# A change to a kernel

A Trainium2 kernel in Tile. Each change is traced through the code before it is run; then its result is given, and at the end why.

## The inputs

From the reference program:

~~~python
kernel_name = 'mk_cond_seq_d1_seqx_r2_4bd396'
~~~

The reference program's inputs, by name, type and shape:

~~~text
x: float32 [8, 1024, 512]
cond_1024: float32 [8, 512]
L0_cond_Wqkv: float32 [512, 1536]
L0_cond_Wproj: float32 [512, 512]
L0_cond_bproj: float32 [512]
L0_cond_W1: float32 [512, 2048]
L0_cond_b1: float32 [2048]
L0_cond_W2: float32 [2048, 512]
L0_cond_b2: float32 [512]
L0_cond_g1: float32 [512]
L0_cond_be1: float32 [512]
L0_cond_g2: float32 [512]
L0_cond_be2: float32 [512]
L0_cond_Wada: float32 [512, 3072]
L0_cond_bada: float32 [3072]
~~~

## The kernel

This version passes the check below. Parts that the changes do not touch are left out, as marked.

~~~python
from contextlib import ExitStack
import concourse.bass as bass
import concourse.tile as tile
from concourse import mybir
from concourse.bass import ts
from concourse.masks import make_causal_mask, make_identity
from concourse._compat import with_exitstack
F32 = mybir.dt.float32
BF16 = mybir.dt.bfloat16
AF = mybir.ActivationFunctionType
ALU = mybir.AluOpType
AX = mybir.AxisListType
PSUM = bass.MemoryType.PSUM
H = 16
EPS = 1e-5
MASKED = -1e30
# ... lines 17 to 36 left out
):
    nc = tc.nc
    B, T, D = x.shape
    HD = W1.shape[1]
    P = 128
    hd = D // H
    scale = float(hd) ** -0.5
    TB = 512
    NTT = TB // P
    NHALF = T // TB
    NC = D // P
    NF = HD // P
    HPG = P // hd
    NMOD = 6 * NC
    NQ = HD // D
    HB = D // 2
    RING = 9
    const = ctx.enter_context(tc.tile_pool(name="const", bufs=1))
    wp = ctx.enter_context(tc.tile_pool(name="wp", bufs=RING))
    kvp = ctx.enter_context(tc.tile_pool(name="kvp", bufs=3))
    act = ctx.enter_context(tc.tile_pool(name="act", bufs=2))
    xrp = ctx.enter_context(tc.tile_pool(name="xrp", bufs=1))
    pp = ctx.enter_context(tc.tile_pool(name="pp", bufs=1))
    rowp = ctx.enter_context(tc.tile_pool(name="rowp", bufs=1))
    tmp = ctx.enter_context(tc.tile_pool(name="tmp", bufs=2))
    small = ctx.enter_context(tc.tile_pool(name="small", bufs=2))
    kept = ctx.enter_context(tc.tile_pool(name="kept", bufs=1, space=bass.MemoryType.DRAM))
    ps_st = ctx.enter_context(tc.tile_pool(name="ps_st", bufs=1, space=PSUM))
    ps_po = ctx.enter_context(tc.tile_pool(name="ps_po", bufs=1, space=PSUM))
    ps_l = ctx.enter_context(tc.tile_pool(name="ps_l", bufs=1, space=PSUM))
    ctx.enter_context(tc.manual_schedule())
    blocks = [(b, h) for b in range(B) for h in range(NHALF)]
    NB = len(blocks)
    now = {"PE": 0.0, "DVE": 0.0, "ACT": 0.0, "POOL": 0.0}
    written, left = {}, {}
    shape = [None]
# ... lines 73 to 76 left out
    table = [None]
    spent = [0.0]
    def due(reads=(), writes=()):
        t = 0.0
        for k in reads:
            t = max(t, written.get(k, 0.0))
# ... lines 83 to 85 left out
    def note(engine, ns, reads=(), writes=(), port=False):
        start = max(now[engine], due(reads, writes))
        if port:
            start = max([start] + [b for a, b in pool_spans if a <= start < b])
        end = start + ns
        now[engine] = end
        if engine == "POOL":
            pool_spans.append((start, end))
            del pool_spans[:-16]
        for k in reads:
            left[k] = max(left.get(k, 0.0), end + SYNC)
        for k in writes:
            written[k] = end + SYNC
        return end
    def note_pe(ns, form, reads=(), writes=()):
        now["PE"] = max(now["PE"], due(reads, writes))
        if shape[0] != form:
            shape[0] = form
            now["PE"] += SWITCH
        note("PE", ns, reads)
        spent[0] += ns
        for k in writes:
            written[k] = now["PE"] + PIPE
    def note_act(ns, func, reads=(), writes=()):
        if func is not None and table[0] != func:
# ... lines 111 to 116 stand in the diff
    margin = [1500]
    def either(out, a, b, op, reads, writes):
        n = 1
        for d in out.shape[1:]:
            n *= d
        on_dve, on_pool = 60 + 1.24 * n, 120 + 2.28 * n
        t = due(reads, writes)
        if max(now["DVE"], t) + on_dve + margin[0] < max(now["POOL"], t) + on_pool:
            nc.vector.tensor_tensor(out, a, b, op)
            note("DVE", on_dve, reads, writes, port=True)
        else:
            nc.gpsimd.tensor_tensor(out, a, b, op)
            note("POOL", on_pool, reads, writes)
    banks = [ps_l.tile([P, TB], F32, tag=f"l{i}", name=f"bank_{i}") for i in range(3)]
    live = [False] * len(banks)
# ... lines 132 to 142 left out
    def copy_out(dst, bank, src, writes=(), last=True):
        key = ("l", bank)
        if sooner([key], writes, 690, 585) == "DVE":
            nc.vector.tensor_copy(dst, src)
            note("DVE", 690, [key], writes)
        else:
            nc.scalar.copy(dst, src)
            note_act(585, None, [key], writes)
        live[bank] = not last
    def combine_out(out, bank, src, other, reads=(), writes=(), op=ALU.add, last=True):
        nc.vector.tensor_tensor(out, src, other, op)
        note("DVE", 690, [("l", bank), *reads], writes)
        live[bank] = not last
    def matmul(ps, lhsT, rhs, start, stop, reads=(), bank=None):
        for j in range(HPG):
            r = slice(j * hd, (j + 1) * hd)
            nc.tensor.matmul(
                ps[r, :], lhsT[:, r], rhs, start=start, stop=stop, skip_group_check=True
            )
        n = 1
        for d in rhs.shape[1:]:
            n *= d
        note_pe(2 * COLUMN * n, "columns", reads, [] if bank is None else [("l", bank)])
# ... lines 166 to 185 left out
    for w in range(1, NB):
        n = w - 1
        m = mlp_steps(n)
        even = blocks[n][1] == 0
        rows_a = [("rows", blocks[n][0], "a")] if even else []
        rows_m = [("rows", blocks[n][0], "m")] if even else []
        own = m[:1] + ([("load_xa", w + 2)] if w + 2 < NB else []) + m[1:3]
        own += [("norm_a", w + 2)] if w + 2 < NB else []
        if w == NB - 1:
# ... lines 195 to 197 left out
        else:
# ... lines 199 to 202 left out
            at = [("at", w + 2)] if w + 2 < NB else []
            if blocks[w][1] == 0:
# ... lines 205 to 210 left out
    n = NB - 1
    plan[NB] = [("load_xr", n), late[0], ("beside", late[1]), ("proj", n), ("mt", n)] + mlp_steps(n)
    kept_sums = {}
    column_source = {"k": (Wqkv, 1), "q": (Wqkv, 0), "v": (Wqkv, 2)}
    def source_of(step):
        kind = step[0]
        if kind == "u":
            return W1, step[-1]
        return column_source[kind]
    ORDER = ("A11", "A12", "S2", "S1", "S3", "S4", "A22")
    DOWN_ORDER = (("A11", "S1"), ("S4", "A12"), ("S2",), ("S3", "A22"))
# ... lines 222 to 228 stand in the diff
        kind = step[0]
        if kind == "mod":
            return [(Wada, step[1], kh, fh) for kh, fh in RAW]
        if kind == "gates":
            return [(Wada, GATES[step[1]][0], kh, fh) for kh, fh in RAW]
        if kind == "beside":
            return pieces_of(step[1])
# ... lines 236 to 243 left out
        if kind == "sums":
            return [(*source_of(step[1:]), kh, fh) for kh, fh in RAW]
        if raw_step(step):
            return []
        if kind in ("k", "q", "v", "u"):
# ... lines 249 to 251 left out
    order = [at for w in range(-1, NB + 1) for step in plan[w] for at in pieces_of(step)]
# ... lines 253 to 256 left out
        parts = sum(8 * MM * len(DOWN_ORDER[step[2]]) for step in plan[w] if step[0] == "d")
        return parts + sum(costs.get(step[0], 0) for step in plan[w])
    ring, used, taken = [], set(), [0]
    def fetch():
        while len(ring) < len(order) and (len(ring) < RING or len(ring) - RING in used):
# ... lines 262 to 266 left out
            w = wp.tile([P, D], F32, tag="w", name=f"w_{i}")
            if len(at) == 4:
                nc.sync.dma_start(w.rearrange("p (k n) -> p k n", n=HB), quarter(*at))
# ... lines 270 to 273 left out
            ring.append(w)
# ... lines 275 to 279 left out
        fetch()
        assert len(ring) > i
        return ring[i]
    def release(*indices):
        used.update(indices)
        fetch()
    def halves(i):
# ... lines 287 to 293 stand in the diff
    for v, n in vecs:
# ... lines 295 to 301 stand in the diff
        for t in range(NTT):
            xt = pool.tile([P, D], F32, tag=tag, name=f"{tag}_{n}_{t}", bufs=NTT)
            nc.sync.dma_start(xt, x[b, h * TB + t * P : h * TB + (t + 1) * P, :])
            tiles.append(xt)
        return tiles
    x_pre = {0: load_x(0, tmp, "hat")}
# ... lines 308 to 331 stand in the diff
    condT = const.tile([P, NC, B], F32, tag="condT", name="condT")
    nc.vector.tensor_copy(condT, pc)
    pcols = banks[1][:, :n_rows]
    nc.tensor.transpose(pcols, rows, ident[:n_rows, :n_rows])
    cols = const.tile([P, n_rows], F32, tag="cols", name="cols")
    nc.vector.tensor_copy(cols, pcols)
    modT = const.tile([P, NMOD, B], F32, tag="modT", name="modT")
    def modulation(i):
        at = take(4)
        part = {kf: halves(j) for kf, j in zip(RAW, at)}
        yield [], [BANK]
        bank = lin_bank()
        pm = banks[bank][:, : NC * B].rearrange("p (c b) -> p c b", b=B)
        for c in range(NC):
            for k in range(NC):
                w = part[k // 2, c // 2][:, k % 2, ts(c % 2, P)]
                matmul(pm[:, c, :], w, condT[:, k, :], k == 0, k == NC - 1, bank=bank)
                note("PE", 90)
                yield [], []
        release(*at)
        combine_out(
            modT[:, ts(i, NC), :],
            bank,
            pm,
            cols[:, O_BADA + i * NC : O_BADA + (i + 1) * NC].unsqueeze(2).to_broadcast([P, NC, B]),
        )
    def half(i, size):
        return slice(i * size, (i + 1) * size)
    def spread(o):
        return cols[:, o : o + NC].unsqueeze(2).to_broadcast([P, NC, B])
    def norm_columns(name, shift_at, gain_at, o_g, o_b):
        gain = const.tile([P, NC, B], F32, tag=f"gain{name}", name=f"gain{name}")
        shift = const.tile([P, NC, B], F32, tag=f"shift{name}", name=f"shift{name}")
        one_plus = small.tile([P, NC, B], F32, tag="onep", name=f"onep{name}")
        nc.vector.tensor_scalar(one_plus, modT[:, ts(gain_at, NC), :], 1.0, None, ALU.add)
        nc.vector.tensor_tensor(gain, one_plus, spread(o_g), ALU.mult)
        nc.vector.tensor_tensor(shift, one_plus, spread(o_b), ALU.mult)
        nc.vector.tensor_tensor(shift, shift, modT[:, ts(shift_at, NC), :], ALU.add)
        return gain, shift
    columns_of = {}
    gate_rows = {}
    kept_rows = {}
    def gates(kind):
        i, bias = GATES[kind]
# ... lines 376 to 384 stand in the diff
        for fh in range(2):
            for k in range(NC):
                if fh + k:
                    yield [], []
                nc.tensor.matmul(
                    ps[:, half(fh, HB)], condT[:, k, :], part[k // 2, fh][:, k % 2, :],
                    start=fh + k == 0, stop=k == NC - 1, skip_group_check=True,
                )
# ... lines 393 to 405 stand in the diff
    jobs = []
    def add_job(job, reads, first=False):
        at = sum(1 for other in jobs if other[2]) if first else len(jobs)
        jobs.insert(at, (job, reads, first))
    def run_jobs(everything=False):
        while jobs and (
            everything or (now["DVE"] <= now["PE"] and due(jobs[0][1]) <= now["PE"])
# ... lines 413 to 415 left out
    def run_pool_jobs(everything=False):
        while pool_jobs and (
            everything or (now["POOL"] <= now["PE"] and due(pool_jobs[0][1]) <= now["PE"])
# ... lines 419 to 422 left out
    def excursion(job, reads, first=False):
        if alone[0]:
            job()
        else:
            excursions.insert(0 if first else len(excursions), (job, reads))
    def run_excursions(limit=None):
        n = len(excursions) if limit is None else min(limit, len(excursions))
# ... lines 430 to 437 left out
    def normalize(tiles, key, sources):
        for t in range(NTT):
            written["hat", key, t] = NEVER
        mv = small.tile([P, NTT, 2], F32, tag="mv", name=f"mv_{key}")
        rstd = small.tile([P, NTT], F32, tag="rstd", name=f"rstd_{key}")
        offset = small.tile([P, NTT], F32, tag="offset", name=f"offset_{key}")
        got = []
        def statistics(t):
            st = small.tile([P, nc.vector.BN_STATS_DIM], F32, tag="st", name=f"st_{key}_{t}")
            nc.vector.bn_stats(st, tiles[t])
            nc.vector.bn_aggr(mv[:, t, :], st)
            note("DVE", 850, [sources[t]], [("mv", key)])
            if t == NTT - 1:
# ... lines 451 to 459 stand in the diff
            for t, xt in enumerate(tiles):
                xh = xt
                if key[0] == "m":
                    xh = tmp.tile([P, D], F32, tag="hat", name=f"xh_{key}_{t}", bufs=NTT)
                if key == "a0" and t % 2:
                    nc.vector.tensor_scalar(
                        xh, xt, rstd[:, t : t + 1], offset[:, t : t + 1], ALU.mult, ALU.add
                    )
                    note("DVE", 700, [("rstd", key)], [("hat", key, t)])
                else:
                    nc.scalar.activation(
                        xh, xt, AF.Identity, bias=offset[:, t : t + 1], scale=rstd[:, t : t + 1]
                    )
                    note_act(800, None, [("rstd", key)], [("hat", key, t)])
                got.append(xh)
            hats[key] = got
        for t in range(NTT):
            add_job(lambda t=t: statistics(t), [sources[t]], key[0] == "m")
    def normalize_tile(xt, key, t, source):
        mv = small.tile([P, 2], F32, tag="mv1", name=f"mv_{key}_{t}")
        rstd = small.tile([P, 1], F32, tag="rstd1", name=f"rstd_{key}_{t}")
        offset = small.tile([P, 1], F32, tag="offset1", name=f"offset_{key}_{t}")
        st = small.tile([P, nc.vector.BN_STATS_DIM], F32, tag="st", name=f"st_{key}_{t}")
# ... lines 483 to 493 stand in the diff
            nc.scalar.activation(xh, xt, AF.Identity, bias=offset, scale=rstd)
            note_act(800, None, [("rstd", key, t)], [("hat", key, t)])
            hats.setdefault(key, []).append(xh)
        return apply
    def modulated(key, gain, shift, b, guards):
        for t in ("B11", "B21", "B22", "T1", "T2", "T3", "T4"):
            written[key, t] = NEVER
        yield [("hat", key, 0), *guards], [BANK]
        got = hats.pop(key)
        xm = act.tile([P, NC, TB], F32, tag="xm", name=f"xm_{key}")
        sums = act.tile([P, 3, 2, HB], F32, tag="t", name=f"t_{key}")
        one, two = slice(0, 2), slice(2, 4)
        left_half, right_half = slice(0, HB), slice(HB, TB)
        part = {
# ... lines 508 to 515 left out
        xm_of[key] = part
        at = {t: (key, t) for t in part}
        for c in range(NC):
# ... lines 519 to 521 left out
            for t in range(NTT):
                if t:
                    yield [("hat", key, t)], []
                nc.tensor.transpose(banks[bank][:, ts(t, P)], got[t][:, ts(c, P)], ident)
                note_pe(TR, "whole", [("hat", key, t)], [("l", bank)])
            writes = [at["B11"], at["T1"]] if c < 2 else [at["B21"], at["B22"]]
            if sooner([("l", bank)], writes, 770, 780) == "DVE":
                nc.vector.tensor_scalar(
                    xm[:, c, :], banks[bank], gain[:, c, b : b + 1], shift[:, c, b : b + 1],
                    ALU.mult, ALU.add,
                )
                note("DVE", 770, [("l", bank)], writes)
            else:
                nc.scalar.activation(
                    xm[:, c, :], banks[bank], AF.Identity,
                    bias=shift[:, c, b : b + 1], scale=gain[:, c, b : b + 1],
# ... lines 538 to 549 left out
        bank = lin_bank()
# ... lines 551 to 555 left out
    qTs, kTs, vs = {}, {}, {}
# ... lines 557 to 562 left out
        at = kept.tile([P, D], F32, tag=f"kept_{LABEL[id(w)]}_{i}_{a}", name=f"kept_{LABEL[id(w)]}_{i}_{a}")
        kept_sums[id(w), i, a] = at
        nc.sync.dma_start(at, piece)
    def weight_sums(step, part):
        w, i = source_of(step)
        stage = act.tile([P, NC, TB], F32, tag="hT", name=f"sums_{step[0]}_{i}", bufs=NQ)
        got = {"A11": part[0, 0], "A12": part[1, 0], "A21": part[0, 1], "A22": part[1, 1]}
        for j, (out, a, b, op) in enumerate(SUMS):
            got[out] = stage[:, j, :].rearrange("p (k n) -> p k n", n=HB)
            nc.gpsimd.tensor_tensor(got[out], got[a], got[b], op)
            keys = [("sums", *step, x) for x in (a, b)]
# ... lines 574 to 578 left out
    def preparation():
        todo = [(w, i) for w in (W1, W2) for i in range(NQ)]
        loaded = []
        def load(w, i):
            stage = act.tile([P, NC, TB], F32, tag="hT", name=f"prep_{LABEL[id(w)]}_{i}", bufs=NQ)
            got = {}
# ... lines 585 to 590 left out
        while loaded:
            if todo:
                load(*todo.pop(0))
            w, i, got, ready = loaded.pop(0)
            if (w is W2, i) == (True, 0):
                written["prepared up"] = 0.0
            for out, a, b, op, name in IN_PLACE:
                yield ready
                keys = [("prep", w is W2, i, a), ("prep", w is W2, i, b)]
# ... lines 600 to 614 left out
    def sum_weights(step):
        at = take(4)
        part = {kf: halves(j) for kf, j in zip(RAW, at)}
# ... lines 618 to 621 left out
    def strassen(step, x, dest, target, row, done):
# ... lines 623 to 631 left out
        def product(a, t, bank=None):
            start = bank is None
            reads = [(x, t)] + ([("sums", *step, a)] if raw and a[0] == "S" else [])
            for i in range(2):
                for k in range(2):
# ... lines 637 to 645 left out
                    first, second = w[a][:, k, :], xm_of[x][t][:, k, :]
# ... lines 647 to 656 left out
        def partial(kind):
            return tmp.tile([P, 2, HB], F32, tag=kind, name=f"{kind}_{name}", bufs=1)
# ... lines 659 to 661 left out
        copy_out(p1, a, blocks_of(a), [k1], last=False)
        before = tail_key[0]
# ... lines 664 to 670 left out
        u2 = partial("u2")
# ... lines 672 to 677 left out
        combine_out(u4, c, blocks_of(c), u2, [k2], [k4], last=False)
        d = yield from product("S3", "T3")
        combine_out(dest(1, 1), d, blocks_of(d), u4, [k4], [target], last=False)
        key = ("tail", *step)
# ... lines 682 to 690 left out
        written[key] = NEVER
# ... lines 692 to 721 left out
    residual, stored = {}, {}
    y_count, y_keys = [0], {}
    def y_key(kind, new=False):
        if kind not in y_keys or new:
# ... lines 726 to 729 left out
    def add_to(xt, other, reads, writes, op=ALU.add):
        either(xt, xt, other, op, [*reads, *writes], writes)
    def project_out(n):
        at = take(NC)
# ... lines 734 to 767 left out
                following = normalize_tile(xt, f"m{n}", t, ("xr", n, t))
# ... lines 769 to 778 left out
            normalize(tiles, f"m{n}", [("xr", n, t) for t in range(NTT)])
# ... lines 780 to 807 left out
    def settle(n, f, t, y, ky):
        c = half(f, HB)
        gate = gate_rows["gm"][:, c].unsqueeze(1).to_broadcast([P, 2, HB])
        keys = [("xr", n, 2 * t), ("xr", n, 2 * t + 1)]
# ... lines 812 to 819 left out
    def down(n, part):
        left_half, right_half = slice(0, HB), slice(HB, TB)
        at = iter(take(NQ * len(DOWN_ORDER[part])))
# ... lines 823 to 834 left out
        def product(operand):
            kh, tokens = places[operand]
            reads = [(n, operand), ("g", n, 2 * kh), ("g", n, 2 * kh + 1)]
            bank = None
            for i in range(NQ):
                p = next(at)
                for k in range(2):
                    c = 2 * i + k
                    hT = hTs[n, 2 * kh + c // NC][:, c % NC, tokens]
                    for m in range(2):
# ... lines 845 to 849 left out
                        matmul(
                            banks[bank][:, ts(m, HB)], hT[:, ts(m, P)], halves(p)[:, k, :],
# ... lines 852 to 854 left out
            return bank, banks[bank].rearrange("p (i n) -> p i n", n=HB)
        def last_product(u3, next_pieces):
            kh, tokens = places["B21"]
            c = half(1, HB)
            gate = gate_rows["gm"][:, c]
            xr = residual[n]
            b, h = blocks[n]
            for m in range(2):
                nc.vector.tensor_tensor(u3[:, m, :], u3[:, m, :], gate, ALU.mult)
                nc.vector.tensor_tensor(xr[:, m, c], xr[:, m, c], u3[:, m, :], ALU.add)
                note("DVE", 800, [key("u3")], [("xr", n, m)])
            for m in range(2):
                yield [(n, "B21")], [BANK]
                bank = lin_bank()
                for i in range(NQ):
                    for k in range(2):
# ... lines 871 to 873 left out
                        hT = hTs[n, 2 * kh + at_q // NC][:, at_q % NC, tokens]
                        matmul(
                            banks[bank][:, :HB], hT[:, ts(m, P)], halves(next_pieces[i])[:, k, :],
                            at_q == 0, at_q == 2 * NQ - 1, [(n, "B21")], bank,
                        )
                y = tmp.tile([P, HB], F32, tag="y", name=f"y_last_{m}")
                nc.vector.tensor_tensor(y, banks[bank][:, :HB], gate, ALU.mult)
                nc.vector.tensor_tensor(xr[:, m, c], xr[:, m, c], y, ALU.add)
                note("DVE", 800, [("l", bank)], [("xr", n, m)])
                live[bank] = False
                r0 = h * TB + m * P
                nc.sync.dma_start(out[b, r0 : r0 + P, :], xr[:, m, :])
            release(*next_pieces)
        def stage(kind, tag, bufs=1):
            return tmp.tile([P, 2, HB], F32, tag=tag, name=f"{kind}_d_{n}", bufs=bufs)
        def key(kind):
            return {"u1": "p1", "u3": "p1", "u5": "u4", "u2": "u2"}.get(kind) or y_key(kind)
# ... lines 891 to 902 stand in the diff
        elif part == 1:
            bank, ps = yield from product("B22")
            got["v3"] = stage("v3", "y", 2)
            y_key("v3", True)
            combine_out(got["v3"], bank, ps, got["u5"], [key("u5")], [key("v3")])
            combine(nc.vector, "B22", "B22", "B12")
            combine(nc.gpsimd, "B11", "B22", "B11")
            bank, ps = yield from product("B21")
            y = stage("y11", "y", 2)
            y_key("y11", True)
            combine_out(y, bank, ps, got["u1"], [key("u1")], [key("y11")])
            combine(nc.gpsimd, "B21", "B21", "B22")
            settle(n, 0, 0, y, key("y11"))
        elif part == 2:
            bank, ps = yield from product("B22")
            u2 = got["u2"] = stage("u2", "u2")
            combine_out(u2, bank, ps, got["u1"], [key("u1")], [key("u2")])
# ... lines 920 to 925 stand in the diff
            u3 = stage("u3", "p1")
            combine_out(u3, bank, ps, u2, [key("u2")], [key("u3")])
            add_to(u5, u3, [key("u3")], [key("u5")])
            settle(n, 1, 1, u5, key("u5"))
            store(n, 1)
            if n == NB - 1:
                yield from last_product(u3, next_pieces=[next(at) for _ in range(NQ)])
                return
            bank, ps = yield from product("B21")
            y = stage("y21", "y", 2)
            y_key("y21", True)
            combine_out(y, bank, ps, u3, [key("u3")], [key("y21")])
# ... lines 938 to 941 left out
    def perform(step):
        kind = step[0]
        if kind == "mod":
            yield from modulation(step[1])
        elif kind == "norm_columns_a":
            columns_of["a"] = norm_columns("a", 0, 1, O_G1, O_BE1)
        elif kind == "gates":
            yield from gates(step[1])
        elif kind == "columns_m":
            columns_of["m"] = norm_columns("m", 3, 4, O_G2, O_BE2)
        elif kind == "load_xa":
            x_pre[step[1]] = load_x(step[1], tmp, "hat")
            written["x", f"a{step[1]}"] = now["PE"] + 6000
        elif kind == "load_xr":
            n = step[1]
            b, h = blocks[n]
            if n == NB - 2:
                xr = kvp.tile([P, NTT, D], F32, tag="kT", name=f"xr_{n}")
            else:
                xr = xrp.tile([P, NTT, D], F32, tag="xr", name=f"xr_{n}")
            residual[n] = xr
            for t in range(NTT):
# ... lines 964 to 1034 left out
        before = spent[0]
        advance(min(threads(), key=lambda thread: wait_of(thread[1])))
# ... lines 1037 to 1069 left out
    groups = [(n, g) for n in range(NB) for g in range(NC)]
    def score_units(n, g):
        h = blocks[n][1]
        whole = [[(qt, kh, 0, TB, g)] for kh in range(h) for qt in range(NTT)]
        for tri in TRIANGLE:
            parts, at = [], 0
            for i in tri:
                w = TB - i * P
                parts.append((NTT - 1 - i, h, at, w, g))
                at += w
            if tri == [2]:
                if g % 2:
                    continue
                parts.append((*parts[0][:2], at, w, g + 1))
            whole.append(parts)
        return [(n, g, parts) for parts in whole]
    def weight_units(n, g):
        h = blocks[n][1]
        whole = [[(k, 0, TB, g)] for k in range(h * NTT)]
        for tri in TRIANGLE:
            parts, at = [], 0
            for i in tri:
                parts.append((h * NTT + i, at, TB - i * P, g))
                at += TB - i * P
            if tri == [2]:
                if g % 2:
                    continue
                parts.append((parts[0][0], at, TB - 2 * P, g + 1))
            whole.append(parts)
        return whole
    units = [u for ng in groups for u in score_units(*ng)]
    first_unit, at_unit = {}, 0
    for ng in groups:
        first_unit[ng] = at_unit
        at_unit += len(score_units(*ng))
    unit_at = [0]
    maxima = {}
    rows_due = []
# ... lines 1108 to 1118 stand in the diff
            if (n, gg) not in maxima:
                maxima[n, gg] = small.tile([P, 2, NTT, HPG], F32, tag="mx", name=f"mx_{n}_{gg}")
        reads = [("qT", n), ("kT", n - h + parts[0][1])]
        if (
            linear_wait() > 3000
            and not any(live)
            and wait_of((reads, ["st"])) > wait_of((reads, [BANK])) + 1000
# ... lines 1126 to 1131 left out
    def scores_by_heads(n, g, parts, reads):
        h = blocks[n][1]
        for some in (range(HPG - 1), range(HPG - 1, HPG)):
            step_aside(reads, [BANK])
            of = {j: lin_bank() for j in some}
            for qt, kh, c0, w, gg in parts:
                for j, bank in of.items():
                    r = slice(j * hd, (j + 1) * hd)
                    nc.tensor.matmul(
                        banks[bank][:, c0 : c0 + w],
                        qTs[n][r, gg, ts(qt, P)],
                        keys_of(n, kh)[r, gg, :w],
                        start=True,
                        stop=True,
                        skip_group_check=True,
# ... lines 1147 to 1166 stand in the diff
        sc = ps_st.tile([P, HPG, TB], F32, tag="st", name=f"sc_{n}_{g}_{parts[0][0]}_{parts[0][1]}")
        for qt, kh, c0, w, gg in parts:
            for j in range(HPG):
                r = slice(j * hd, (j + 1) * hd)
                nc.tensor.matmul(
                    sc[:, j, c0 : c0 + w],
                    qTs[n][r, gg, ts(qt, P)],
                    keys_of(n, kh)[r, gg, :w],
                    start=True,
                    stop=True,
# ... lines 1177 to 1203 stand in the diff
        engine.tensor_copy(high, m)
        engine.tensor_tensor(rest, m, high, ALU.subtract)
        engine.tensor_copy(middle, rest)
        engine.tensor_tensor(low, rest, middle, ALU.subtract)
        for _ in range(4):
            if on_pool:
                note("POOL", 250, [("mx", n, g)], [("rows", n, g)])
            else:
                note("DVE", 180, [("mx", n, g)], [("rows", n, g)], port=True)
        rows_due.append((n, g))
    def maxima_rows():
        while rows_due:
# ... lines 1216 to 1218 left out
            for qt in range(NTT):
                for j in range(HPG):
                    r = slice(j * hd, (j + 1) * hd)
                    nc.tensor.matmul(
                        banks[bank][r, ts(qt, P)], mcols[:, qt, r], ident_b,
                        start=True, stop=True, skip_group_check=True,
                    )
            note_pe(TB * COLUMN / 2, "columns", [("rows", n, g)], [("l", bank)])
            row = tmp.tile([P, TB], BF16, tag="mrow", name=f"mrow_{n}_{g}")
            nc.scalar.copy(row, banks[bank])
            note_act(585, None, [("l", bank)], [("mrow", n, g)])
            live[bank] = False
            m_rows[n, g] = row
    free_p = list(range(3))
    first_end, unadded = (0, NC - 1), []
    outs, totals = {}, {}
    def weights_T(n, g, parts):
        h = blocks[n][1]
        qT = qTs[n]
        reads = [("qT", n), ("kT", n)] + [("mrow", n, gg) for gg in {part[3] for part in parts}]
# ... lines 1239 to 1244 stand in the diff
                nc.tensor.matmul(
# ... lines 1246 to 1263 stand in the diff
                )
            note_pe(2.5 * COLUMN * w, "rows", reads, ["st"])
# ... lines 1266 to 1271 stand in the diff
            for _, c0, _, _ in parts:
                diagonal = pT[:, :, c0 : c0 + P]
                nc.gpsimd.affine_select(
                    diagonal,
                    diagonal,
                    pattern=[[0, HPG], [1, P]],
                    compare_op=ALU.is_ge,
# ... lines 1279 to 1282 left out
                note("POOL", 700, [("p", slot)], [("p", slot)])
        return pT, slot
    def weigh(n, g, parts, pT, slot, last):
        h = blocks[n][1]
        reads = [("p", slot), ("v", n - h + parts[-1][0] // NTT)]
# ... lines 1288 to 1291 left out
        for k, c0, w, _ in parts:
            v = vs[n - h + k // NTT]
            for j in range(HPG):
                r = slice(j * hd, (j + 1) * hd)
                nc.tensor.matmul(
                    po[r, TB - w :],
                    v[:, k % NTT, g * P + j * hd : g * P + (j + 1) * hd],
                    pT[:, j, c0 : c0 + w],
                    start=(k == 0),
                    stop=last,
                    skip_group_check=True,
                )
            note_pe(2 * COLUMN * w, "columns", reads, ["po"])
    def finish(n, g):
# ... lines 1306 to 1309 left out
        bank = lin_bank()
        terms = [(0, TB, acc, slot)] + [(c0, w, pT, slot) for parts, pT, slot in more for _, c0, w, _ in parts]
        for i, (c0, w, term, held) in enumerate(terms):
            for j in range(HPG):
                r = slice(j * hd, (j + 1) * hd)
                nc.tensor.matmul(
                    banks[bank][r, TB - w :], ones[:, :hd], term[:, j, c0 : c0 + w],
                    start=i == 0, stop=i == len(terms) - 1, skip_group_check=True,
                )
            note_pe(2 * COLUMN * w, "columns", [("acc", n, g), ("p", held)], [("l", bank)])
        free_p.extend([slot, *(held for *_, held in more)])
# ... lines 1321 to 1363 stand in the diff
            unadded.append((parts, pT, slot))
            return
        acc, first = totals[n, g]
        for _, c0, w, _ in parts:
            for j in range(HPG):
                into = acc[:, j, TB - w :]
                keys = [("p", slot)], [("acc", n, g), ("p", first)]
                if j % 2 and (n, g) == groups[-1]:
                    nc.vector.tensor_tensor(into, into, pT[:, j, c0 : c0 + w], ALU.add)
                    note("DVE", 150 + 2 * w, *keys, port=True)
                else:
                    nc.gpsimd.tensor_tensor(into, into, pT[:, j, c0 : c0 + w], ALU.add)
                    note("POOL", 230 + 2.07 * w, *keys)
    def attend():
        previous = None
        for n in range(NB):
            h = blocks[n][1]
            slots = []
            mine = sum(exp_need(parts) for g in range(NC) for parts in weight_units(n, g))
            for g in range(NC):
# ... lines 1384 to 1386 left out
                for k in range(n_slots):
                    upto = len(units)
                    if nxt < len(groups):
                        lo, m = first_unit[groups[nxt]], len(score_units(*groups[nxt]))
                        upto = lo + min(m, -(-(k + 2) * m // over))
                        if (n, g) == (0, NC - 1) and k < n_slots - 1:
                            upto = lo + k
                        if k == n_slots - 1 and nxt + 1 < len(groups):
                            upto += max(1, len(score_units(*groups[nxt + 1])) // n_slots)
                    slots.append((g, k, n_slots, upto))
            mine += sum(score_need(*unit) for unit in units[unit_at[0] : slots[-1][3]])
            stream["rate"] = planned_time(n) / mine * (0.7 if n == 0 else 1.0)
            written["free for k", n + 2 if n % 2 else n + 1] = 0.0
            written["free for k", n + 1] = 0.0
            for g, k, n_slots, upto in slots:
# ... lines 1402 to 1419 left out
                while unit_at[0] < upto:
                    ns = score_need(*units[unit_at[0]])
# ... lines 1422 to 1424 left out
                    pace(ns)
                if previous is None:
                    maxima_rows()
        return previous
    def close(n, g, parts, pT, slot, last):
        until(lambda: n - blocks[n][1] + parts[-1][0] // NTT in valued)
        own, other = [[part for part in parts if (part[3] == g) == of] for of in (True, False)]
# ... lines 1432 to 1434 left out
        elif parts[0][0] > 0 and (n, g) != first_end:
            free_p.append(slot)
        if parts[0][0] == 0:
            totals[n, g] = (pT, slot)
            if (n, g) in shared:
# ... lines 1440 to 1442 left out
                if (n, g) != first_end:
                    free_p.append(slot)
# ... lines 1445 to 1448 left out
        scores(*units[unit_at[0]])
        unit_at[0] += 1
    def pace(ns):
        stream["due"] += ns * stream["rate"]
    def exp_need(parts):
        used = parts[-1][1] + parts[-1][2]
# ... lines 1455 to 1461 stand in the diff
        written["attended", n] = NEVER
        written["v done", n] = NEVER
        written["m used", n] = NEVER
        if n > 1:
            written["free for v", n] = NEVER
        if n > 2:
            written["free for k", n] = NEVER
    for t in range(NTT):
        written["att", NB - 1, t] = NEVER
    normalize(x_pre.pop(0), "a0", [("x", "a0")] * NTT)
# ... lines 1472 to 1478 left out
    until(lambda: main[0] is None)
    alone[0] = False
    open_main(range(NB + 1), 1.0)
# ... lines 1482 to 1486 left out
    written["attended", NB - 1] = 0.0
# ... lines 1488 to 1507 left out
_OUTS = [((8, 1024, 512), "float32")]
def kernel(**inputs):
# ... lines 1510 to 1516 left out
    for name in _INS:
        a = _np.ascontiguousarray(inputs[name])
        arrays[f"in_{name}_dram"] = a
        args.append(
            nc.dram_tensor(
# ... lines 1522 to 1524 left out
    for i, (shape, dtype) in enumerate(_OUTS):
        dt = _mybir.dt.from_np(_np.dtype(dtype))
        args.append(nc.dram_tensor(f"out_{i}_dram", shape, dt, kind="ExternalOutput").ap())
# ... lines 1528 to 1530 left out
    got = tuple(r.results[0][f"out_{i}_dram"] for i in range(len(_OUTS)))
    return got[0]
~~~

## The check

Each version is built for the chip and then run in the instruction-level simulator with its race detector on. The run must end, and the outputs must be finite and agree with the reference within bounds. A version can fail by a data race, a semaphore race, a deadlock, NaN or inf, wrong values, a read of memory that it has not written, or a refusal by the build. The simulator fills memory that was never written with NaN and refuses most reads of bytes that still belong to an earlier tile. Tile gives a tile its slot at its first write; tiles of one tag take their slots in the order in which the code first writes them, while other ready work may be reordered; a deadlock over slots is found when the kernel is built. The race detector takes semaphore waits and drains, with what follows from them, as order. Queue order serves between TensorE's matmuls and transposes, except in the row-tile case below; on another engine it does not order a compute instruction's write after an earlier compute instruction's read, whatever the distance. It also counts as data races, when nothing orders them, two engines on one PSUM bank and 32-partition quadrant, reads included; two matmuls from different row tiles of one tiling mode into one bank and quadrant; and two Pool instructions in which different Q7 cores both read or both write the same 16 partitions, the cores being counted from each operand's start partition. A wait on an engine's compute instruction covers its earlier compute instructions. Most reads of SBUF or PSUM bytes last written under another tensor's name are refused, padding included.

## Change 1, to the kernel above

~~~diff
--- before.py
+++ after.py
@@ -111,6 +111,9 @@
             table[0] = func
             ns += TABLE
         note("ACT", ns, reads, writes)
+    def exp_table():
+        if table[0] != "exp":
+            nc.scalar.preload_act_table_set("natural_log_exp_and_others")
     def sooner(reads, writes, dve, act):
         t = due(reads, writes)
         return "DVE" if max(now["DVE"], t) + dve <= max(now["ACT"], t) + act else "ACT"
@@ -222,7 +225,7 @@
     AT = {"A11": (0, 0), "A12": (1, 0), "A22": (1, 1)}
     FULL = {"A11": (0, 0), "A12": (1, 0), "A21": (0, 1), "A22": (1, 1)}
     RAW = ((0, 0), (1, 0), (0, 1), (1, 1))
-    GATES = {"a": (2, bproj), "m": (5, b2)}
+    GATES = {"a": (2, bproj), "m": (5, None)}
     def raw_step(step):
         return step[0] in ("k", "q", "v") and step[1] == 0
     def pieces_of(step):
@@ -287,7 +290,7 @@
         return piece(i).rearrange("p (k n) -> p k n", n=HB)
     cond_sb = tmp.tile([P, TB], F32, tag="y", name="cond_sb")[:B, :]
     nc.sync.dma_start(cond_sb, cond)
-    vecs = [(g1, NC), (be1, NC), (g2, NC), (be2, NC), (bproj, NC), (b2, NC), (b1, NF), (bada, NMOD)]
+    vecs = [(g1, NC), (be1, NC), (g2, NC), (be2, NC), (bproj, NC), (b1, NF), (bada, NMOD)]
     n_rows = sum(n for _, n in vecs)
     rows = tmp.tile([P, TB], F32, tag="y", name="rows")[:n_rows, :P]
     at, r0 = [], 0
@@ -295,7 +298,7 @@
         nc.scalar.dma_start(rows[r0 : r0 + n, :], v.rearrange("(c p) -> c p", p=P))
         at.append(r0)
         r0 += n
-    O_G1, O_BE1, O_G2, O_BE2, O_BPROJ, O_B2, O_B1, O_BADA = at
+    O_G1, O_BE1, O_G2, O_BE2, O_BPROJ, O_B1, O_BADA = at
     def load_x(n, pool, tag):
         b, h = blocks[n]
         tiles = []
@@ -308,24 +311,26 @@
     fetch()
     ident = const.tile([P, P], F32, tag="ident", name="ident")
     make_identity(nc, ident)
-    mask = const.tile([P, 2 * P], F32, tag="mask", name="mask")
-    for i in range(2):
-        make_causal_mask(nc, mask[:, ts(i, P)], MASKED)
+    mask = const.tile([P, TB], F32, tag="mask", name="mask")
+    nc.gpsimd.memset(mask, 0.0)
+    make_causal_mask(nc, mask[:, TB - P :], MASKED)
     eps = const.tile([P, 1], F32, tag="eps", name="eps")
     nc.gpsimd.memset(eps, EPS)
     ones = const.tile([P, P], F32, tag="ones", name="ones")
     nc.gpsimd.memset(ones, 1.0)
     minus_ones = const.tile([P, P], BF16, tag="minus_ones", name="minus_ones")
     nc.gpsimd.memset(minus_ones, -1.0)
+    b2_rows = const.tile([P, 2, HB], F32, tag="b2_rows", name="b2_rows")
+    nc.scalar.dma_start(b2_rows.rearrange("p a n -> p (a n)"), b2.unsqueeze(0).to_broadcast([P, D]))
+    nc.gpsimd.tensor_tensor(b2_rows[:, 1, :], b2_rows[:, 1, :], b2_rows[:, 0, :], ALU.subtract)
     mcols = const.tile([P, NTT, P], BF16, tag="mcols", name="mcols")
     nc.gpsimd.memset(mcols, 0.0)
     ident_b = const.tile([P, P], BF16, tag="ident_b", name="ident_b")
     nc.vector.tensor_copy(ident_b, ident)
     cond_act = tmp.tile([P, TB], F32, tag="top", name="cond_act", bufs=1)[:B, :]
     nc.scalar.activation(cond_act, cond_sb, AF.Silu)
-    warm = const.tile([P, 1], F32, tag="warm", name="warm")
-    nc.scalar.activation(warm, eps, AF.Sqrt)
-    table[0] = "sqrt"
+    exp_table()
+    table[0] = "exp"
     pc = banks[0][:, : NC * B].rearrange("p (c b) -> p c b", b=B)
     for c in range(NC):
         nc.tensor.transpose(pc[:, c, :], cond_act[:, ts(c, P)], ident[:B, :B])
@@ -376,9 +381,10 @@
         at = take(4)
         part = {kf: halves(j) for kf, j in zip(RAW, at)}
         b_gate = tmp.tile([P, D], F32, tag="y", name=f"b_gate_{kind}")[:B, :]
-        b_out = tmp.tile([P, D], F32, tag="y", name=f"b_out_{kind}")[:B, :]
         nc.sync.dma_start(b_gate, bada[i * D : (i + 1) * D].unsqueeze(0).to_broadcast([B, D]))
-        nc.sync.dma_start(b_out, bias.unsqueeze(0).to_broadcast([B, D]))
+        if bias is not None:
+            b_out = tmp.tile([P, D], F32, tag="y", name=f"b_out_{kind}")[:B, :]
+            nc.sync.dma_start(b_out, bias.unsqueeze(0).to_broadcast([B, D]))
         yield [], [BANK]
         bank = lin_bank()
         ps = banks[bank][:B, :]
@@ -393,13 +399,16 @@
                 note_pe(2 * COLUMN * HB, "columns", [], [("l", bank)])
         release(*at)
         combine_out(b_gate, bank, ps, b_gate)
-        nc.vector.tensor_tensor(b_out, b_out, b_gate, ALU.mult)
-        note("DVE", 700, port=True)
-        for name, row in ((f"g{kind}", b_gate), (f"gb{kind}", b_out)):
+        made = [(f"g{kind}", b_gate)]
+        if bias is not None:
+            nc.vector.tensor_tensor(b_out, b_out, b_gate, ALU.mult)
+            note("DVE", 700, port=True)
+            made.append((f"gb{kind}", b_out))
+        for name, row in made:
             kept_rows[name] = kept.tile([B, D], F32, tag=f"kept_{name}", name=f"kept_{name}")
             nc.sync.dma_start(kept_rows[name], row)
     def gate_broadcasts(b, kind):
-        for name in (f"g{kind}", f"gb{kind}"):
+        for name in [name for name in (f"g{kind}", f"gb{kind}") if name in kept_rows]:
             row = rowp.tile([P, D], F32, tag=f"row{name}", name=f"row_{name}_{b}")
             nc.sync.dma_start(row, kept_rows[name][b : b + 1, :].to_broadcast([P, D]))
             gate_rows[name] = row
@@ -451,9 +460,10 @@
                 excursion(root, [("mv", key)])
                 excursion(apply, [("rstd", key)])
         def root():
-            nc.scalar.activation(rstd, mv[:, :, 1], AF.Sqrt, bias=eps)
-            note_act(300, "sqrt", [("mv", key)], [("rstd", key)])
-            nc.vector.reciprocal(rstd, rstd)
+            exp_table()
+            nc.scalar.activation(rstd, mv[:, :, 1], AF.Ln, bias=eps)
+            nc.scalar.activation(rstd, rstd, AF.Exp, scale=-0.5)
+            note_act(500, "exp", [("mv", key)], [("rstd", key)])
             nc.vector.scalar_tensor_tensor(offset, mv[:, :, 0], -1.0, rstd, ALU.mult, ALU.mult)
             note("DVE", 360, [("rstd", key)], [("rstd", key)], port=True)
         def apply():
@@ -483,11 +493,12 @@
         nc.vector.bn_stats(st, xt)
         nc.vector.bn_aggr(mv, st)
         note("DVE", 850, [source], [("mv", key, t)])
-        nc.scalar.activation(rstd, mv[:, 1:2], AF.Sqrt, bias=eps)
-        note_act(300, "sqrt", [("mv", key, t)], [("rstd", key, t)])
+        exp_table()
+        nc.scalar.activation(rstd, mv[:, 1:2], AF.Ln, bias=eps)
+        nc.scalar.activation(rstd, rstd, AF.Exp, scale=-0.5)
+        note_act(500, "exp", [("mv", key, t)], [("rstd", key, t)])
         written["hat", key, t] = NEVER
         def apply():
-            nc.vector.reciprocal(rstd, rstd)
             nc.vector.scalar_tensor_tensor(offset, mv[:, 0:1], -1.0, rstd, ALU.mult, ALU.mult)
             note("DVE", 360, [("rstd", key, t)], [("rstd", key, t)], port=True)
             xh = tmp.tile([P, D], F32, tag="hat", name=f"xh_{key}_{t}", bufs=NTT)
@@ -891,12 +902,11 @@
         got = partials
         if part == 0:
             yield [("g", n, 0), ("g", n, 1), "prepared"], []
-            for i in range(NTT):
-                add_to(residual[n][:, i, :], gate_rows["gbm"], [("row", "gbm")], [("xr", n, i)])
             combine(nc.vector, "B12", "B12", "B11")
             bank, ps = yield from product("B11")
             got["u1"] = stage("p1", "p1")
-            copy_out(got["u1"], bank, ps, [key("u1")])
+            b2_low = b2_rows[:, :1, :].to_broadcast([P, 2, HB])
+            combine_out(got["u1"], bank, ps, b2_low, [], [key("u1")])
             bank, ps = yield from product("B12")
             got["u5"] = stage("p5", "u4")
             copy_out(got["u5"], bank, ps, [key("u5")])
@@ -920,6 +930,7 @@
             v3 = got["v3"]
             add_to(v3, u2, [key("u2")], [key("v3")])
             settle(n, 0, 1, v3, key("v3"))
+            add_to(u2, b2_rows[:, 1:, :].to_broadcast([P, 2, HB]), [], [key("u2")])
         else:
             u2, u5 = got["u2"], got["u5"]
             bank, ps = yield from product("B11")
@@ -1108,11 +1119,6 @@
     m_rows = {}
     def keys_of(n, kh):
         return kTs[n - blocks[n][1] + kh]
-    def diagonals(parts, sc):
-        if parts[-1][4] == parts[0][4]:
-            first, span = parts[0][3] - P, len(parts) * P
-            return span, sc[:, :, first : first + span]
-        return 2 * P, sc.rearrange("p j (a c) -> p j a c", c=2 * P)[:, :, :, P:]
     def scores(n, g, parts):
         h = blocks[n][1]
         for gg in {part[4]: None for part in parts}:
@@ -1147,20 +1153,27 @@
                     )
                 note_pe(2 * COLUMN * w, "rows", reads, [("l", bank) for bank in of.values()])
             for j, bank in of.items():
-                if parts[0][1] == h:
-                    span, place = diagonals(parts, banks[bank].unsqueeze(1))
-                    place = place[:, 0]
-                    shape_of = mask[:, :span]
-                    if len(place.shape) == 3:
-                        shape_of = shape_of.rearrange("p (a c) -> p a c", c=P)
-                    nc.vector.tensor_tensor(place, place, shape_of, ALU.add)
-                    note("DVE", 120 + 1.04 * span, [("l", bank)])
-                for qt, kh, c0, w, gg in parts:
-                    nc.vector.tensor_reduce(
-                        maxima[n, gg][:, kh, qt, j : j + 1], banks[bank][:, c0 : c0 + w], axis=AX.X, op=ALU.max
-                    )
-                    note("DVE", 170 + w, [("l", bank)], [("mx", n, gg)])
+                row_maxima(n, parts, (j, j + 1), banks[bank].unsqueeze(1), [("l", bank)])
                 live[bank] = False
+    def row_maxima(n, parts, heads, sc, keys):
+        h = blocks[n][1]
+        lo, hi = heads
+        for qt, kh, c0, w, gg in parts:
+            mx = maxima[n, gg]
+            if kh < h:
+                nc.vector.tensor_reduce(
+                    mx[:, 0, qt, lo:hi], sc[:, :, c0 : c0 + w], axis=AX.X, op=ALU.max
+                )
+                note("DVE", 170 + 1.04 * (hi - lo) * w, keys, [("mx", n, gg)])
+                continue
+            for j in range(lo, hi):
+                some = sc[:, j - lo, c0 : c0 + w]
+                first = mx[:, 0, qt, j : j + 1] if h else MASKED
+                nc.vector.tensor_tensor_reduce(
+                    some, some, mask[:, TB - w :], 1.0, first, ALU.add, ALU.max,
+                    mx[:, 1, qt, j : j + 1],
+                )
+                note("DVE", 80 + 1.04 * w, keys, [("mx", n, gg)])
     def scores_at_once(n, g, parts, reads):
         h = blocks[n][1]
         step_aside(reads, ["st"])
@@ -1177,27 +1190,13 @@
                     skip_group_check=True,
                 )
             note_pe(2 * COLUMN * w, "rows", reads, ["st"])
-        if parts[0][1] == h:
-            span, place = diagonals(parts, sc)
-            shape_of = mask[:, :span].unsqueeze(1)
-            if len(place.shape) == 4:
-                shape_of = shape_of.rearrange("p o (a c) -> p o a c", c=P)
-            nc.vector.tensor_tensor(place, place, shape_of.to_broadcast(place.shape), ALU.add)
-            note("DVE", 165 + 4.16 * span, ["st"])
-        for qt, kh, c0, w, gg in parts:
-            nc.vector.tensor_reduce(
-                maxima[n, gg][:, kh, qt, :], sc[:, :, c0 : c0 + w], axis=AX.X, op=ALU.max
-            )
-            note("DVE", 170 + 4.14 * w, ["st"], [("mx", n, gg)])
+        row_maxima(n, parts, (0, HPG), sc, ["st"])
     def split_maxima(n, g, h):
         mx = maxima.pop((n, g))
-        m = mx[:, 0, :, :]
+        m = mx[:, 1, :, :]
         split = mcols.rearrange("p t (j c) -> p t j c", c=hd)
         high, middle, low = (split[:, :, :, i] for i in range(3))
         rest = small.tile([P, NTT, HPG], F32, tag="rest", name=f"rest_{n}_{g}")
-        if h:
-            nc.vector.tensor_tensor(m, m, mx[:, 1, :, :], ALU.max)
-            note("DVE", 180, [("mx", n, g)], [("mx", n, g)], port=True)
         ready = due([("mx", n, g)])
         on_pool = max(now["POOL"], ready) + 1000 < max(now["DVE"], ready) + 2200
         engine = nc.gpsimd if on_pool else nc.vector
@@ -1239,6 +1238,18 @@
         step_aside(reads, ["st"])
         st = ps_st.tile([P, HPG, TB], F32, tag="st", name=f"st_{n}_{g}_{parts[0][0]}")
         for k, c0, w, gg in parts:
+            row = m_rows[n, gg]
+            for j in range(HPG):
+                r = slice(j * hd, (j + 1) * hd)
+                nc.tensor.matmul(
+                    st[:, j, c0 : c0 + w],
+                    minus_ones[r, :],
+                    row[r, TB - w :],
+                    start=(c0 == 0),
+                    stop=False,
+                    skip_group_check=True,
+                )
+        for k, c0, w, gg in parts:
             kT = keys_of(n, k // NTT)
             for j in range(HPG):
                 r = slice(j * hd, (j + 1) * hd)
@@ -1246,18 +1257,6 @@
                     st[:, j, c0 : c0 + w],
                     kT[r, gg, ts(k % NTT, P)],
                     qT[r, gg, TB - w :],
-                    start=(c0 == 0),
-                    stop=False,
-                    skip_group_check=True,
-                )
-        for k, c0, w, gg in parts:
-            row = m_rows[n, gg]
-            for j in range(HPG):
-                r = slice(j * hd, (j + 1) * hd)
-                nc.tensor.matmul(
-                    st[:, j, c0 : c0 + w],
-                    minus_ones[r, :],
-                    row[r, TB - w :],
                     start=False,
                     stop=True,
                     skip_group_check=True,
@@ -1266,6 +1265,7 @@
         slot = free_p.pop(0)
         pT = pp.tile([P, HPG, TB], F32, tag=f"p{slot}", name=f"pT_{n}_{g}_{parts[0][0]}")
         used = parts[-1][1] + parts[-1][2]
+        exp_table()
         nc.scalar.activation(pT[:, :, :used], st[:, :, :used], AF.Exp, scale=scale)
         note_act(170 + 3.34 * used, "exp", ["st"], [("p", slot)])
         if parts[0][0] >= h * NTT:
@@ -1321,43 +1321,37 @@
         top = tmp.tile([P, TB], F32, tag="top", name=f"top_{n}_{g}", bufs=1)
         rec = tmp.tile([P, TB], F32, tag="rec", name=f"rec_{n}_{g}", bufs=1)
         kr = "rec"
-        nc.scalar.copy(rec, banks[bank])
-        note_act(585, None, [("l", bank)], [kr])
+        exp_table()
+        nc.scalar.activation(rec, banks[bank], AF.Ln)
+        note_act(585, "exp", [("l", bank)], [kr])
         live[bank] = False
         nc.scalar.copy(top, outs.pop((n, g)))
         note_act(585, None, ["po"], ["top"])
-        part = TB // 4
-        def invert(i):
-            some = rec[:, i * part : (i + 1) * part]
-            nc.vector.reciprocal(some, some)
-            note("DVE", 920, [kr], [kr])
+        def invert(some=slice(0, TB)):
+            exp_table()
+            nc.scalar.activation(rec[:, some], rec[:, some], AF.Exp, scale=-1.0)
+            note_act(170 + 0.84 * (some.stop - some.start), "exp", [kr], [kr])
         if (n, g) == groups[-1]:
             for i in range(NTT):
-                invert(i)
-                some = slice(i * part, (i + 1) * part)
+                some = slice(i * P, (i + 1) * P)
+                invert(some)
                 nc.vector.tensor_tensor(qTs[n][:, g, some], top[:, some], rec[:, some], ALU.mult)
                 note("DVE", 200, [kr, "top"], [("att", n, i)])
             return
         if (n, g) == first_end:
-            for i in range(NTT):
-                invert(i)
+            invert()
             nc.vector.tensor_tensor(qTs[n][:, g, :], top, rec, ALU.mult)
             note("DVE", 700, [kr, "top"], [("att", n)], port=True)
             written["attended", n] = 0.0
             return
-        def quotient():
-            invert(3)
-            if n == NB - 1 and g == NC - 2:
-                nc.vector.tensor_tensor(qTs[n][:, g, :], top, rec, ALU.mult)
-                note("DVE", 700, [kr, "top"], [("att", n)], port=True)
-            else:
-                nc.gpsimd.tensor_tensor(qTs[n][:, g, :], top, rec, ALU.mult)
-                note("POOL", 1285, [kr, "top"], [("att", n)])
-            if g == NC - 1:
-                written["attended", n] = 0.0
-        for i in range(3):
-            add_job(lambda i=i: invert(i), [kr], g == NC - 1)
-        add_job(quotient, [kr], g == NC - 1)
+        invert()
+        if n == NB - 1 and g == NC - 2:
+            nc.vector.tensor_tensor(qTs[n][:, g, :], top, rec, ALU.mult)
+            note("DVE", 700, [kr, "top"], [("att", n)], port=True)
+        else:
+            either(qTs[n][:, g, :], top, rec, ALU.mult, [kr, "top"], [("att", n)])
+        if g == NC - 1:
+            written["attended", n] = 0.0
     shared = {}
     def add_weights(n, g, parts, pT, slot):
         if (n, g) == first_end:
@@ -1455,7 +1449,7 @@
         return 600 + 900 * used / TB
     def score_need(n, g, parts):
         ns = 300 + sum(100 + 2100 * w / TB for _, _, _, w, _ in parts)
-        return ns + (150 + 550 * len(parts) if parts[0][1] == blocks[n][1] else 0)
+        return ns + 200 * len(parts)
     needs = sum(exp_need(parts) for n in range(NB) for g in range(NC) for parts in weight_units(n, g))
     needs += sum(score_need(*unit) for unit in units)
     for n in range(NB):
~~~

### Trace

1. Hunks in diff order.
- `exp_table()` preloads the ln/exp activation set when the modelled table is not "exp".
- `GATES["m"]` loses b2, and `vecs` and `O_*` lose b2, so `rows` and `cols` shrink.
- `mask` becomes [128,512], zeros then a causal block. `b2_rows` [128,2,256] is new in SBUF. The Sqrt warm-up goes.
- `gates` and `gate_broadcasts` skip `gbm`.
- `root` and `normalize_tile` use Ln then Exp instead of Sqrt then reciprocal.
- `down` part 0 adds b2_low to u1. Part 2 adds the b2 difference to u2.
- `diagonals` goes. `row_maxima` replaces the mask add plus reduce, on `banks[bank]` and on tag "st".
- `split_maxima` takes `mx[:, 1]` and drops the max of the two halves.
- `weights_T` issues the minus_ones matmuls before the kT matmuls.
- `finish` inverts by Ln and Exp on ScalarE. `score_need` changes.

2. Row counts. D = 512 gives NC = 4 and NMOD = 24. Five vectors of NC make 20, plus NF and 24. If NF is 16, the count goes from 64 to 60 rows. `n_rows` is the sum, and `at` gets seven entries for seven names. This is consistent.

3. Is `b2_rows` written before it is read? The scalar-queue DMA fills all 512 columns, and then `b2_rows[:, 1, :] - b2_rows[:, 0, :]` runs on gpsimd over SBUF. Both name the tile, so the dependency is tracked. Its 2 KiB, together with mask's extra 1 KiB, is small growth against removed row tiles; the whole space sum cannot be formed from the printed lines.

4. b2 algebra. Column half 0 is settled from `y11` (u1 plus a product) and from `v3` plus u2, and both carry b2_low through u1. After `settle(n, 0, 1, v3, key("v3"))`, u2 gains b2_high − b2_low. Part 3 builds u3 from u2, so half 1 carries b2_high. In the last block `u3[:, m, :] * gate` takes the bias along with it. The u1 combine has one PSUM operand and one SBUF operand, which is legal on VectorE. The arithmetic replaces `gbm` correctly.

5. rstd. exp(−0.5·ln(var+eps)) equals 1/sqrt. In `normalize_tile` the removed reciprocal in `apply` matches. The in-place `rstd` operations follow one another on one tile, whose order Tile supplies. Both functions sit in one set, which agrees with what the Trainium skill states on table sets (ScalarE: Activation LUTs). The preload itself is not described there.

6. `weights_T` order. For each head j, the target is `st[:, j, ...]`, one 2 KiB bank, and only row tile j writes it, so row tiles do not share banks. The first part has c0 = 0 and start=True, which clears the bank's bits. A second part with start=False finds clear bits and overwrites. The kT matmuls then add on set bits. The Trainium skill (PSUM) states exactly this clear, overwrite and add rule. The group is complete in either order.

7. `finish`. Ln reads PSUM `banks[bank]` and writes SBUF `rec`. Exp with scale −1 inverts it. `either` reads `top`, `rec` and writes qT, all SBUF, so gpsimd is permitted. `live[bank] = False` stays after the only bank read.

8. `row_maxima`, h = 0 block (n = 0). Every part has kh = 0 = h, so `kh < h` is false and `first = MASKED`. The output goes to `mx[:, 1, qt, j]`, and `split_maxima` reads `mx[:, 1]`. For w = 512, `mask[:, 0:]` has its causal block in the last 128 columns. For w = 256, `mask[:, 256:]` is 128 zeros plus the block. Both are right. Nothing writes `mx[:, 0]` in this block.

9. h = 1 block (n = 1), g = 0. `whole = [[(qt, kh, 0, TB, g)] for kh in range(h) for qt in range(NTT)]` gives four units with kh = 0. Each runs `tensor_reduce` into `mx[:, 0, qt, lo:hi]` of `maxima[1, 0]`. The triangle units follow, with `first = mx[:, 0, qt, j : j + 1]`, already written for g = 0.

10. Does every triangle part come after the whole units of its own group? For `tri == [2]` and even g, the code does `parts.append((*parts[0][:2], at, w, g + 1))`. With g = 0 and i = 2, the unit is [(1, 1, 0, 256, 0), (1, 1, 256, 256, 1)]. The second part belongs to gg = 1. TRIANGLE's value is left out, but the removed `diagonals` had a branch for `parts[-1][4] != parts[0][4]`, and this branch of `score_units` exists only for that entry.

11. Units run in order: `units = [u for ng in groups for u in score_units(*ng)]`, consumed by `scores(*units[unit_at[0]])`. All units of (1, 0) precede those of (1, 1). So at the shared unit no kh = 0 unit of (1, 1) has run.

12. In `scores`, (1, 1) is not in `maxima`, so `small.tile([P, 2, NTT, HPG], tag="mx")` is created. The next printed line is `reads = ...`; there is no memset between. `row_maxima` reaches part (1, 1, 256, 256, 1): h = 1 and kh = 1, so `first = mx[:, 0, 1, 0:1]` of the fresh tile. That [P, 1] operand has no writer under this name; its writer is the later `mx[:, 0, qt, lo:hi]` for (1, 1), qt = 1.

13. What lies there? With two "mx" slots used alternately, (1, 1) lands where (0, 1) and (0, 3) were. Step 8 shows those tiles wrote only `mx[:, 1]`, so the bytes were never written and hold NaN. With the other slot the read is refused too. Either way the order is fixed by emission, not by timing.

14. Did the earlier code close this? It reduced each half into its own column of `mx` and joined them in `split_maxima` after all units, so order did not matter. The removed `if h: ... ALU.max` was that join. The new chain needs kh = 0 first, which the shared unit breaks for odd g in every h = 1 block.

15. Ranking. The b2, rstd, matmul-order and inverse hunks hold on the printed lines. The fault of step 12 occurs on every schedule, in the first h = 1 block. Its later effect would be a wrong maximum, but the read of the unwritten operand comes first. The forecast is a refusal or NaN at that read, classed as a read of memory never written or still another tile's.

Verdict before the run: it reads memory that it has not written, or goes out of bounds (chance of passing: 4 in 100).

### Result

The version read memory that it had not written, or went out of bounds.

~~~text
RuntimeError: Attempt to read data for sbuf tensor mx_1_1_2292 (id: 204) accessed memory that's uninitialized
~~~

## Trying a fix

Step 12 found this fault: `mx_1_1` in the message is its tile of (1, 1), read as `first` by the shared unit. Odd groups therefore need a `MASKED` seed there and a join of both halves in `split_maxima`; clearing the tile alone would lose the kh = 0 maximum.

~~~diff
--- before.py
+++ after.py
@@ -1169,5 +1169,5 @@
             for j in range(lo, hi):
                 some = sc[:, j - lo, c0 : c0 + w]
-                first = mx[:, 0, qt, j : j + 1] if h else MASKED
+                first = mx[:, 0, qt, j : j + 1] if h and gg == parts[0][4] else MASKED
                 nc.vector.tensor_tensor_reduce(
                     some, some, mask[:, TB - w :], 1.0, first, ALU.add, ALU.max,
@@ -1198,4 +1198,7 @@
         high, middle, low = (split[:, :, :, i] for i in range(3))
         rest = small.tile([P, NTT, HPG], F32, tag="rest", name=f"rest_{n}_{g}")
+        if h and g % 2:
+            nc.vector.tensor_tensor(m, m, mx[:, 0, :, :], ALU.max)
+            note("DVE", 180, [("mx", n, g)], [("mx", n, g)], port=True)
         ready = due([("mx", n, g)])
         on_pool = max(now["POOL"], ready) + 1000 < max(now["DVE"], ready) + 2200
~~~

The shared part no longer reads its group's first half. By `split_maxima`, an odd group's four kh = 0 units and all its triangle parts have run, so both operands of the join are written. The other parts keep the chain within their own group. No tile is added. The remaining risk is a fault hidden further on, in the late `down` parts or the new Ln and Exp chains; those hold on the printed lines, so a pass is likely. Chance of passing: 84 in 100.

The patched version passed the check.

The run confirms that the seed and the join close the fault; the patched version was not run on a chip. The patch cures it: both halves enter the maximum. That `split_maxima` runs only after all of an odd group's units rests on its call, which stands in left-out lines; the pass is in keeping with it. It gives up the join-free chain for odd groups of h = 1 blocks, with one more Vector instruction each. The join spans all four qt, though only qt = 1 lacks its kh = 0 part. `score_units` could instead leave the borrowed part in its own group.

## Why change 1 failed

The deciding rule is the check's: most reads of SBUF or PSUM must follow a write of the same bytes under the same tensor's name. Here emission order already breaks it, because `units` puts the borrowed part of an odd group before that group's kh = 0 units, so no semaphore or slot order could help.

On a chip (not run), the code puts whatever bytes lie there into the maximum and leaves out the kh = 0 columns for those rows. A large leftover would spoil the softmax.

The earlier kernel reduced both halves separately and joined them at the end, which made their order harmless.

The trace in hindsight. Steps 10 to 12 decided it, and they hold. Recounted: NHALF is 2, so block 1 has h = 1; four kh = 0 units per group; `NTT - 1 - i` with i = 2 gives qt = 1; its width is 512 − 256 = 256. Two "mx" slots in turn do put (1, 1) after (0, 1) and (0, 3), neither of which wrote the first half. Step 10 rested partly on TRIANGLE, whose value is left out; the result bears it out. Step 15 left open never-written bytes or another tile's; the message says uninitialized. The pass of the patched version agrees with step 15, which found the other hunks it ranked to hold.

To carry over. When a join after a loop becomes a running seed inside it, list the units in emission order, and check that each seed, above all for parts borrowed from a later group, is written before its first read.
